# A change to a kernel

A Trainium2 kernel in raw Bass. Each change is traced through the code before it is run; then its result is given, and at the end why.

## The inputs

From the reference program:

~~~python
kernel_name = 'mk_xattn_ffn_d2_seqx_r4_75a13c'
~~~

The reference program's inputs, by name, type and shape:

~~~text
x: float32 [4, 512, 512]
itok_BxS_13_99985: int32 [4, 512]
ctx_2048: float32 [4, 512, 512]
L0_ffn_norm_w: float32 [512]
L0_ffn_w_gv: float32 [4096, 512]
L0_ffn_w_out: float32 [512, 2048]
L1_xattn_Wq: float32 [512, 512]
L1_xattn_Wg: float32 [512, 512]
L1_xattn_bg: float32 [512]
L1_xattn_Wkv: float32 [1024, 512]
L1_xattn_Wo: float32 [512, 512]
L1_ffn_gate_w: float32 [16, 512]
L1_ffn_w_gate: float32 [16, 512, 352]
L1_ffn_w_up: float32 [16, 512, 352]
L1_ffn_w_down: float32 [16, 352, 512]
L1_ffn_sw_gate: float32 [512, 704]
L1_ffn_sw_up: float32 [512, 704]
L1_ffn_sw_down: float32 [704, 512]
~~~

## The kernel

This version passes the check below. Parts that the changes do not touch are left out, as marked.

~~~python
from contextlib import ExitStack
import itertools
import numpy as np
import concourse.bass as bass
from concourse import mybir
fp32, f32r, bf16, i32 = mybir.dt.float32, mybir.dt.float32r, mybir.dt.bfloat16, mybir.dt.int32
ALU, ACT, AX = mybir.AluOpType, mybir.ActivationFunctionType, mybir.AxisListType
P = 128
B, S, D = 4, 512, 512
T = B * S
TT = T // P
KD = D // P
# ... lines 13 to 17 left out
HID = 2048
QB = 127.0
MAGIC = 12582912.0
HEADS = 16
HD = D // HEADS
# ... lines 23 to 43 left out
def constants(nc, g, ctx):
    def sb(name, shape, dt):
        return ctx.enter_context(nc.sbuf_tensor(name, shape, dt))
    g.bank = [ctx.enter_context(nc.psum_tensor(f"bank{n}", [P, 512], fp32)) for n in range(8)]
# ... lines 48 to 69 left out
    def sem(name):
        made.append(nc.alloc_semaphore(name=f"{stage}_{name}"))
        return made[-1]
# ... lines 73 to 87 left out
def front_experts0(nc, g, io):
    ctx = ExitStack()
    with ctx:
        sem = semaphores(nc, ctx, "f")
        BATCHES = B - 1
        TILES = BATCHES * 4
        CHUNKS, RING, HALF = 24, 3, KD // 2
        VW = P + 2
        NH = P // HD
        SW = P + NH
# ... lines 98 to 101 left out
        summ = low.take("summ", [P, KD, SW], fp32)
        summ_h, summ_l = [low.take(n, [P, KD * SW], f32r) for n in ("summ_h", "summ_l")]
# ... lines 104 to 145 left out
        s = {n: sem(n) for n in (
            "idle_ready made_step made tok_in ctx_hi ctx_lo c0_hi c0_lo wk_hi wk_lo wv_hi wv_lo mask_ready counted hot_ready sorted_ready idx_ready route_step "
            "k_ready v_ready kneg_ready kexp_ready kf_ready k_hi k_lo v_hi v_lo ones_ready kv_used "
            "bd_ready summ_taken summ_ready summ_hi summ_lo summ_out wsum_ready wtot_ready wall_ready scales_ready winv_ready").split()}
# ... lines 150 to 154 left out
        stats_ready, mv_ready, var_ready, rstd_ready, shift_ready, xn_ready = [
            sem(n) for n in "stats_ready mv_ready var_ready rstd_ready shift_ready xn_ready".split()]
        xT_ready, x_hi, x_lo, a_ready, sil_ready, mid_ready = [sem(n) for n in "xT_ready x_hi x_lo a_ready sil_ready mid_ready".split()]
        mT_ready, m_hi, m_lo, y_ready, y_added = [sem(n) for n in "mT_ready m_hi m_lo y_ready y_added".split()]
# ... lines 159 to 179 left out
        with nc.Block() as block:
# ... lines 181 to 224 left out
            def _(gp):
# ... lines 226 to 252 left out
                def store(b):
                    for part, (ready, mine) in enumerate((("summ_hi", summ_h), ("summ_lo", summ_l))):
                        gp.wait_ge(s[ready], b + 1)
                        gp.dma_start(g.summ_dram[b, part, :, :], f(mine[:, :])).then_inc(s["summ_out"], 16)
# ... lines 257 to 270 left out
                for n in range(2):
                    ins = gp.memset(f(v_h[n][:, :, P:VW]), 1.0)
                ins.then_inc(s["ones_ready"], 1)
# ... lines 274 to 292 left out
            def _(act):
                def split_ctx(b):
                    act.wait_ge(ctx_in[b % 2], (b + 1) // 2 * 16)
                    act.activation(g.ctx_h[:, b, :], ctx_raw[b % 2][:, :], ACT.Copy).then_inc(s["ctx_hi"], 1)
                def split_summary(b):
# ... lines 298 to 300 left out
                    act.activation(summ_h[:, :], summ[:, :, :].rearrange("p k n -> p (k n)"), ACT.Copy).then_inc(s["summ_hi"], 1)
# ... lines 302 to 311 left out
                def split_x(t):
# ... lines 313 to 315 left out
                    act.activation(x_h[t % 2][:, :, :].rearrange("p k n -> p (k n)"), xbank_of(t)[:, :], ACT.Copy).then_inc(x_hi, 1)
# ... lines 317 to 321 left out
                def split_mid(t):
# ... lines 323 to 325 left out
                    act.activation(m_h[:, :, :].rearrange("p k n -> p (k n)"), mbank[t % 2][:, :], ACT.Copy).then_inc(m_hi, 1)
# ... lines 327 to 330 left out
                def context_tile(t):
                    act.wait_ge(c0_in[t], 16)
                    act.activation(g.ctx_h[:, 0, tile(t)], ctx_raw[0][:, tile(t)], ACT.Copy).then_inc(s["c0_hi"], 1)
                context_tile(0)
                for k in range(KD):
                    act.wait_ge(wk_in[k], 16)
                    act.activation(wkv_h[:, k, 0:D], wkv_raw[:, k, 0:D], ACT.Copy).then_inc(s["wk_hi"], 1)
                for k in range(KD):
                    act.wait_ge(wv_in[k], 16)
                    act.activation(wkv_h[:, k, D:2 * D], wkv_raw[:, k, D:2 * D], ACT.Copy).then_inc(s["wv_hi"], 1)
# ... lines 341 to 343 left out
                for n in range(TILES):
# ... lines 345 to 347 left out
                    if n == TILES - 1:
                        act.wait_ge(s["kf_ready"], n + 1)
                        act.activation(k_h[n % 2][:, :], kf[n % 2][:, :], ACT.Copy).then_inc(s["k_hi"], 1)
# ... lines 351 to 353 left out
                    act.activation(v_h[n % 2][:, :, 0:P], vbank[n % 2][:, :].rearrange("p (k n) -> p k n", n=P), ACT.Copy).then_inc(s["v_hi"], 1)
                    if n < TILES - 1:
                        act.wait_ge(s["kf_ready"], n + 1)
                        act.activation(k_h[n % 2][:, :], kf[n % 2][:, :], ACT.Copy).then_inc(s["k_hi"], 1)
# ... lines 358 to 365 left out
                def quantise(c):
                    out = 0 if c < 16 else 1
                    mine = wraw[(CHUNKS + c) % RING]
                    ready, count = in_ring(CHUNKS + c)
                    act.wait_ge(ready, count)
                    act.activation(mine[:, :], mine[:, :], ACT.Copy, bias=MAGIC, scale=winv[:, out:out + 1]).then_inc(w_round, 1)
                    act.wait_ge(w_round, c + 1)
                    act.activation(g.w3[:, c * 1024:(c + 1) * 1024], mine[:, :], ACT.Sign, bias=less_magic[:, 0:1]).then_inc(w_done, 1)
# ... lines 374 to 400 left out
            def _(pe):
                def project(n):
# ... lines 403 to 405 left out
                    for half, bank, free, ready in ((0, kbank, "kf_ready", "k_ready"), (1, vbank, "v_lo", "v_ready")):
                        if n >= 2:
                            pe.wait_ge(s[free], n - 1)
                        for k in range(KD):
                            if n == 0:
                                pe.wait_ge(s[("wk_lo", "wv_lo")[half]], k + 1)
                            col = t * D + k * P
                            last = mm3(pe, bank[n % 2][:, :], [x[:, b, col:col + P] for x in (g.ctx_h, g.ctx_l)],
                                       [x[:, k, half * D:(half + 1) * D] for x in (wkv_h, wkv_l)], k == 0, k == KD - 1)
# ... lines 415 to 489 left out
                def kept_tile(t, half, out):
                    for k in range(KD):
                        mm3(pe, out[:, :], [x[:, B - 1, t * D + k * P:t * D + (k + 1) * P] for x in (g.ctx_h, g.ctx_l)],
                            [x[:, k, half * D:(half + 1) * D] for x in (wkv_h, wkv_l)], k == 0, k == KD - 1)
# ... lines 494 to 533 left out
            def _(v):
                n_step = [0]
                def then(ins):
                    n_step[0] += 1
                    ins.then_inc(s["route_step"], 1)
# ... lines 539 to 587 left out
                def take_summary(b):
# ... lines 589 to 593 left out
                    for c in range(KD - 1):
                        v.tensor_tensor(summ[:, c, 0:P], bd_bank[c][:, 0:P], g.headmask[:, :], ALU.mult)
                        v.tensor_tensor(summ_more[:, c, :], bd_bank[c][:, VW:VW + P], g.headmask[:, :], ALU.mult)
                        v.tensor_tensor(summ[:, c, P:SW], heads, bd_bank[c][:, P:P + 1].to_broadcast([P, NH]), ALU.mult)
                    last = bd_bank[0][:, VW + P:2 * VW + P]
                    v.tensor_tensor(summ[:, KD - 1, 0:P], last[:, 0:P], g.headmask[:, :], ALU.mult)
                    v.tensor_tensor(summ[:, KD - 1, P:SW], heads, last[:, P:P + 1].to_broadcast([P, NH]), ALU.mult).then_inc(s["summ_taken"], 1)
# ... lines 601 to 722 left out
def ffn0_to_experts1(nc, g, io):
    ctx = ExitStack()
    with ctx:
        sem = semaphores(nc, ctx, "m")
        HALF = HID // 2
        NH = P // HD
        SW = P + NH
# ... lines 730 to 756 left out
        dz, z = low.take("a1_dz", [P, HEADS], fp32), low.take("a1_z", [P, HEADS], fp32)
# ... lines 758 to 761 left out
        summ = after_wq.take("a1_summ", [P, KD, 2, SW], f32r)
# ... lines 763 to 766 left out
        e = sg
        after_h2 = Cursor(nc, wide)
        raw_g, raw_o = [after_h2.take(f"a1_raw_{n}", [P, KD * D], fp32) for n in "go"]
        q_second = Cursor(nc, wide).take("a1_q_second", [P, 2, KD * S], f32r)
        work = Cursor(nc, wide_q).take("a1_work", [P, 4 * D], fp32)
        att = [work[:, u * D:(u + 1) * D] for u in range(2)]
        a_xn = [work[:, (2 + u) * D:(3 + u) * D] for u in range(2)]
        after_xn = Cursor(nc, turned_rows)
        bias_rows, th = after_xn.take("a1_bias_rows", [P, D], fp32), after_xn.take("a1_th", [P, D], fp32)
        after_w3 = Cursor(nc, g.w3_at)
        wq, wg, wo = [[after_w3.take(f"a1_{n}_{part}", [P, KD, D], f32r) for part in "hl"] for n in ("wq", "wg", "wo")]
        raw = raw_q, raw_g, raw_o
        a_q = [[x[:, part, :] for part in range(2)] for x in (q_first, q_second)]
        places = {"rows": g.rows_at, "q_first": ffn_rows, "e": g.rows_at + 4 * TT * D, "q_second": wide, "smalls": smalls, "raw_q": raw_q_at,
                  "wq": g.w3_at, "wg": g.w3_at + 8 * KD * D, "wo": g.w3_at + 16 * KD * D}
        stage = shared_experts1(nc, g, io, lambda name: sem(f"s_{name}"), places)
        shared_pieces = stage["pieces"]
        VW = P + 2
        WHOLE = KD * S
        assert g.kept_at == g.rows_at + 2 * 4 * D and g.kept_at + 2 * 8 * KD * D == ffn_rows
        ctx3 = [x[:, B - 1, :] for x in (g.ctx_h, g.ctx_l)]
        early = Cursor(nc, g.xT_at)
        kexp, kf = early.some(2, "c_kexp", [P, D], fp32), early.some(2, "c_kf", [P, D], fp32)
        k_h, k_l = early.some(2, "c_k_h", [P, D], f32r), early.some(2, "c_k_l", [P, D], f32r)
        v_h = early.some(2, "c_v_h", [P, KD, VW], f32r)
        assert early.at <= g.ctx_at + 4 * (B - 1) * WHOLE
        early = Cursor(nc, g.ctx_at + 4 * B * WHOLE)
        v_l = early.some(2, "c_v_l", [P, KD, P], f32r)
        c_summ = early.take("c_summ", [P, KD, SW], fp32)
        c_summ_h, c_summ_l = [early.take(f"c_summ_{n}", [P, KD * SW], f32r) for n in "hl"]
        assert early.at <= g.ctx_at + 4 * (2 * B - 1) * WHOLE
        kbank, cvbank, bd_bank = g.kept_kbank, g.kept_vbank, g.bank[4:6]
        CT = S // P
        K_KEPT, V_KEPT = 2, 1
        feature_in, neg_ready, exp_ready, feature_ready, feature_hi, feature_lo = [
            sem(n) for n in "feature_in neg_ready exp_ready feature_ready feature_hi feature_lo".split()]
        ones_ready, cv_ready, v_hi, v_lo, kv_used = [sem(n) for n in "ones_ready cv_ready v_hi v_lo kv_used".split()]
        summ_ready, summ_hi, summ_lo, summ_out = [sem(n) for n in "summ_ready summ_hi summ_lo summ_out".split()]
        norm_in = sem("norm_in")
        x_in = [sem(f"x_in{u}") for u in range(3)]
        stats_ready, mv_ready, h_ready, am_ready, inv_ready = [sem(n) for n in "stats_ready mv_ready h_ready am_ready inv_ready".split()]
        pool_pre, scaled_rows, norm_ready, amax_ready, qs_ready = [sem(n) for n in "pool_pre scaled_rows norm_ready amax_ready qs_ready".split()]
        rows_ready, h_scaled, q_ready, qT_ready, qT_copied = [sem(n) for n in "rows_ready h_scaled q_ready qT_ready qT_copied".split()]
        g_ready, v_ready, sg_ready, h2_ready = [sem(n) for n in "g_ready v_ready sg_ready h2_ready".split()]
        am2_ready, amax2_ready, qs2_ready, deq2_ready = [sem(n) for n in "am2_ready amax2_ready qs2_ready deq2_ready".split()]
        h2_scaled, q2_low, q2_high, q2T_ready, q2T_copied = [sem(n) for n in "h2_scaled q2_low q2_high q2T_ready q2T_copied".split()]
        o_ready, x2_ready, stats2_ready, mv2_ready, pool_post, shift2_ready = [
            sem(n) for n in "o_ready x2_ready stats2_ready mv2_ready pool_post shift2_ready".split()]
        xn_ready, xT_ready, x_hi, x_lo = [sem(n) for n in "xn_ready xT_ready x_hi x_lo".split()]
        w_in = [sem(f"{n}_in") for n in ("wq", "wg", "wo")]
        w_hi, w_lo = sem("w_hi"), sem("w_lo")
# ... lines 818 to 824 stand in the diff
        l_ready, l_copied = [sem(n) for n in "l_ready l_copied".split()]
        xn_out, x3_out, x3_late = [sem(f"xn_out{u}") for u in range(2)], sem("x3_out"), sem("x3_late")
        EARLY = 3 * TT // 4
        TURNED = (1, 2)
        lT = e[1][0:2 * E1, :]
        ROUTED = 4 + 2 * len(TURNED)
        def logits_at(s):
            return s if s < 4 else ROUTED + s - 4 * (B - 1)
        def turned_at(b):
            return 4 + 2 * (b - 1)
        vbank, gbank, tbank, obank, sbank = g.bank[0:2], g.bank[2:4], [x[:, :].bitcast(bf16) for x in g.bank[4:6]], g.bank[6], g.bank[7]
        sbank_b = sbank[:, :].bitcast(bf16)
        nbank, qbank, a_gbank, abank, a_obank, xbank, lbank = g.bank[0:2], g.bank[2], g.bank[3], g.bank[4], g.bank[5], g.bank[6], g.bank[7]
        first_q = [g.bank[2], g.bank[3], g.bank[0], g.bank[1]]
        w_out = g.w3[:, KD * 2 * HID:].rearrange("p (k n) -> p k n", n=D)
        def w_gv(k, col):
            return g.w3[:, k * 2 * HID + col:k * 2 * HID + col + 512]
        def have(t):
            return 0 <= t < TT
        def tokens(t):
            return slice(t * P, (t + 1) * P)
        def half(n):
            return slice(n * HALF, (n + 1) * HALF)
        def q_of(n):
            return first_q[n] if n < KD else abank if n == KD + 1 else qbank
        with nc.Block() as block:
            @block.sync
            def _(sp):
                shared = stage["sync"](sp)
                pieces_loaded = {n: () for n in range(TT)} | {11: (0, 1, 2), 12: (3, 4), 13: (5, 6), 14: (7, 8), 15: (9,)}
                def summaries(b):
                    for part in range(2):
                        sp.dma_start(f(summ[:, :, part, :]), g.summ_dram[b, part, :, :].rearrange("p (k n) -> p k n", n=SW)).then_inc(summ_in, 16)
                def weights(n, src):
                    sp.dma_start(raw[n][:, :], src.rearrange("p k n -> p (k n)")).then_inc(w_in[n], 16)
                sp.dma_start(norm_b[:, :], io["norm_w"][0, :].partition_broadcast(P)).then_inc(norm_in, 16)
                for part, (ready, mine) in enumerate(((summ_hi, c_summ_h), (summ_lo, c_summ_l))):
                    sp.wait_ge(ready, 1)
                    sp.dma_start(g.summ_dram[B - 1, part, :, :], f(mine[:, :])).then_inc(summ_out, 16)
                weights(0, io["wq"])
                sp.dma_start(r_raw[:, :, :], io["router"]).then_inc(r_in, 16)
                sp.wait_ge(norm_in, 16)
                sp.wait_ge(summ_out, 32)
                sp.wait_ge(q2_low, TT - 1)
                sp.wait_ge(q2_high, TT - 1)
                weights(1, io["wg"])
                sp.wait_ge(w_lo, FIRST[1])
                summaries(0)
                sp.wait_ge(q2_low, TT)
                sp.wait_ge(q2_high, TT)
                weights(2, io["wo"])
                sp.wait_ge(xT_ready, TT - 1)
                sp.dma_start(bias_rows[:, :], io["bg"][0, :].partition_broadcast(P)).then_inc(bias_in, 16)
                for s in range(TT):
                    if s in (2, 6, 10):
                        sp.wait_ge(n_ready, s + 2)
# ... lines 881 to 885 left out
                    if s == 11:
                        sp.wait_ge(n_ready, EARLY)
# ... lines 888 to 895 left out
            def _(gp):
                shared = stage["gpsimd"](gp)
                n_pre, n_post = [0], [0]
                def then_pre(ins):
                    n_pre[0] += 1
                    ins.then_inc(pool_pre, 1)
                    gp.wait_ge(pool_pre, n_pre[0])
                def then_post(ins):
                    n_post[0] += 1
                    ins.then_inc(pool_post, 1)
# ... lines 906 to 944 left out
                for t in range(2):
                    ins = gp.memset(f(v_h[t][:, :, P:VW]), 1.0)
                ins.then_inc(ones_ready, 1)
# ... lines 948 to 981 left out
            def _(act):
                shared = stage["scalar"](act)
                def context(t):
# ... lines 985 to 990 left out
                    act.activation(v_h[t % 2][:, :, 0:P], cvbank[t % 2][:, :].rearrange("p (k n) -> p k n", n=P), ACT.Copy).then_inc(v_hi, 1)
                    act.wait_ge(feature_ready, t + 1)
                    act.activation(k_h[t % 2][:, :], kf[t % 2][:, :], ACT.Copy).then_inc(feature_hi, 1)
                def quantise(t):
                    act.wait_ge(qs_ready, t + 1)
                    act.wait_ge(am_ready, t + 1)
                    act.activation(h[t % 2][:, :], h[t % 2][:, :], ACT.Copy, bias=MAGIC, scale=qs[t % 3][:, 0:1]).then_inc(h_scaled, 1)
# ... lines 998 to 1001 left out
                def copy_qT(t):
                    act.wait_ge(qT_ready, t + 1)
                    act.activation(qT[t % 2][:, :], sbank_b[:, 0:D], ACT.Copy).then_inc(qT_copied, 1)
# ... lines 1005 to 1010 left out
                    act.activation(sg[c % 2][:, :], gbank[c % 2][:, :], ACT.Silu, scale=deq[t % 3][:, 0:1]).then_inc(sg_ready, 1)
                def scale2(t, n):
                    act.wait_ge(qs2_ready, t + 1)
                    act.activation(h2[t % 2][:, half(n)], h2[t % 2][:, half(n)], ACT.Copy, bias=MAGIC, scale=qs2[t % 3][:, 0:1]).then_inc(h2_scaled, 1)
                def high(t):
                    act.wait_ge(h2_scaled, 2 * t + 2)
                    if t:
                        act.wait_ge(q2T_ready, 2 * t)
                    act.activation(q2[:, half(1)], h2[t % 2][:, half(1)], ACT.Copy, bias=-MAGIC).then_inc(q2_high, 1)
                def copy_q2T(t, n):
                    act.wait_ge(q2T_ready, 2 * t + n + 1)
                    if t:
                        act.wait_ge(o_ready, t)
                    act.activation(q2T[:, half(n)], tbank[n][:, :], ACT.Copy).then_inc(q2T_copied, 1)
                def normalise(t):
                    act.wait_ge(shift2_ready, t + 1)
                    if t >= 2:
                        act.wait_ge(xT_ready, t - 1)
                    act.activation(xn[t % 2][:, :], g.rows[:, t, :], ACT.Identity, bias=shift2[t % 3][:, 0:1], scale=rstd2[t % 3][:, 0:1]).then_inc(xn_ready, 1)
                def split_x(t):
                    act.wait_ge(xT_ready, t + 1)
                    if t == 0:
                        act.wait_ge(summ_out, 32)
                    act.activation(g.xT_h[:, :, tokens(t)], sbank[:, :].rearrange("p (k n) -> p k n", n=P), ACT.Copy).then_inc(x_hi, 1)
                def split_w(n, k):
                    w = (wq, wg, wo)[n]
                    if k == 0:
                        act.wait_ge(w_in[n], 16)
                        if n == 0:
                            act.wait_ge(v_ready, 4 * TT)
                        if n == 2:
                            act.wait_ge(o_ready, TT)
                    act.activation(w[0][:, k, :], raw[n][:, k * D:(k + 1) * D], ACT.Copy).then_inc(w_hi, 1)
                def phi(n):
                    act.wait_ge(feature_in, CT - K_KEPT + n + 1)
                    if n >= 2:
                        act.wait_ge(feature_lo, CT + n - 1)
                    act.activation(e[n % 2][:, :], q_of(n)[:, :], ACT.Relu, scale=-1.0).then_inc(neg_ready, 1)
                    act.wait_ge(neg_ready, CT + n + 1)
                    act.activation(e[n % 2][:, :], e[n % 2][:, :], ACT.Exp, scale=-1.0).then_inc(exp_ready, 1)
                def split_q(n):
                    b, c = n // KD, n % KD
                    act.wait_ge(feature_ready, CT + n + 1)
                    if b == 1 and c == 0:
                        act.wait_ge(w_lo, FIRST["r"])
                    if b >= 2 and c == 0:
                        act.wait_ge(n_ready, 4 * (b - 1))
                    act.activation(a_q[b % 2][0][:, c * S:(c + 1) * S], e[n % 2][:, :], ACT.Copy).then_inc(feature_hi, 1)
                def tanh(s):
                    act.wait_ge(biased, s + 1)
                    act.activation(th[:, :], th[:, :], ACT.Tanh, scale=0.5).then_inc(th_ready, 1)
# ... lines 1062 to 1067 stand in the diff
                def turned_logits(b):
                    act.wait_ge(l_ready, turned_at(b) + 1)
                    act.wait_ge(feature_lo, CT + TT)
                    act.activation(lT, lbank[0:2 * E1, :], ACT.Copy).then_inc(l_copied, 1)
                def batch_logits(b):
                    act.wait_ge(l_ready, turned_at(b) + 2)
                    act.activation(g.logits[:, 4 * b:4 * b + 4, :], lbank[:, 0:4 * 2 * E1].rearrange("p (t n) -> p t n", n=2 * E1), ACT.Copy).then_inc(l_copied, 1)
                def logits(s):
                    act.wait_ge(l_ready, logits_at(s) + 1)
                    act.activation(g.logits[:, s, :], lbank[:, 0:2 * E1], ACT.Copy).then_inc(l_copied, 1)
                def query_weights():
                    for k in range(KD):
                        split_w(0, k)
                def query(n):
                    phi(n)
                    split_q(n)
                act.wait_ge(ones_ready, 1)
                context(0)
                context(1)
                quantise(0)
                context(2)
                copy_qT(0)
                residual(0)
                context(3)
                quantise(1)
                act.activation(first_silu[:, :], g.zeros[:, 0:1], ACT.Silu)
                residual(1)
                for i in range(TT):
                    if have(i - 2):
                        copy_q2T(i - 2, 0)
                    silu(i, 0)
                    if i == 0:
                        silu(0, 1)
                        act.wait_ge(summ_ready, 1)
                        act.activation(c_summ_h[:, :], c_summ[:, :, :].rearrange("p k n -> p (k n)"), ACT.Copy).then_inc(summ_hi, 1)
                        copy_qT(1)
                        silu(0, 2)
                        quantise(2)
                        silu(0, 3)
                        residual(2)
                        continue
                    if have(i - 3):
                        split_x(i - 3)
                    if have(i - 2):
                        copy_q2T(i - 2, 1)
                    if i > 1 and have(i + 1):
                        quantise(i + 1)
                    silu(i, 1)
                    if have(i - 1):
                        scale2(i - 1, 0)
                        scale2(i - 1, 1)
                    if i == 1:
                        silu(1, 2)
                    high(i - 1)
                    if have(i + 1):
                        copy_qT(i + 1)
                    if i == 1:
                        silu(1, 3)
                    if have(i + 2):
                        residual(i + 2)
                    if i > 1:
                        silu(i, 2)
                        silu(i, 3)
                    if have(i - 2):
                        normalise(i - 2)
                copy_q2T(TT - 2, 0)
                copy_q2T(TT - 2, 1)
                query_weights()
                split_x(TT - 3)
                scale2(TT - 1, 0)
                scale2(TT - 1, 1)
                high(TT - 1)
                copy_q2T(TT - 1, 0)
                copy_q2T(TT - 1, 1)
                normalise(TT - 2)
                query(0)
                phi(1)
                split_x(TT - 2)
                split_q(1)
                for k in range(KD):
                    split_w(1, k)
                phi(2)
                normalise(TT - 1)
                split_q(2)
                query(3)
                split_w(2, 0)
                split_w(2, 1)
                phi(4)
                split_x(TT - 1)
# ... lines 1157 to 1168 stand in the diff
                    if s == 1:
                        tanh(1)
                    if s + KD + 1 < TT:
                        query(s + KD + 1)
                    elif s + 1 < TT:
                        tanh(s + 1)
                    if s >= 2:
                        a_split_x(s - 2)
                    if s and s + KD + 1 < TT:
                        tanh(s + 1)
                    if s in (10, 14):
                        turned_logits(s // 4 - 1)
                    if s in (11, 15):
                        batch_logits(s // 4 - 1)
                    if s >= 3 and (s - 3) // 4 not in TURNED:
                        logits(s - 3)
                split_att(TT - 1)
                act.wait_ge(gate_ready, TT)
                shared["split_w"](2 * (TT - 1 - EARLY) - 2)
                shared["split_w"](2 * (TT - 1 - EARLY) - 1)
                act.wait_ge(x3_out, 16 * EARLY)
                shared["activate"](0)
                shared["split_w"](6)
                shared["split_w"](7)
                a_split_x(TT - 2)
                logits(TT - 3)
                shared["activate"](1)
                act.wait_ge(ao_ready, TT)
                shared["split_w"](8)
                shared["split_w"](9)
                a_split_x(TT - 1)
                logits(TT - 2)
                shared["activate"](2)
                act.wait_ge(feature_lo, CT + TT)
                shared["split_w"](10)
                shared["split_w"](11)
                logits(TT - 1)
                shared["softmax"]()
                shared["split_w"](12)
                shared["activate"](3)
                shared["split_w"](13)
                shared["split_w"](14)
                act.wait_ge(x3_late, 16 * (TT - EARLY))
                shared["activate"](4)
                shared["split_w"](15)
                shared["split_w"](16)
                shared["activate"](5)
                for n in range(SFT, B * SFT):
                    shared["activate"](n)
                shared["body"]()
            @block.tensor
            def _(pe):
                shared = stage["tensor"](pe)
                def keys_values(t):
                    for half, bank, free, ready, kept in ((0, kbank, feature_ready, feature_in, K_KEPT), (1, cvbank, v_lo, cv_ready, V_KEPT)):
# ... lines 1224 to 1227 left out
                        for k in range(KD):
                            last = mm3(pe, bank[t % 2][:, :], [x[:, t * D + k * P:t * D + (k + 1) * P] for x in ctx3],
                                       [x[:, k, half * D:(half + 1) * D] for x in (g.wkv_h, g.wkv_l)], k == 0, k == KD - 1)
# ... lines 1231 to 1250 left out
                def expand(t, c):
# ... lines 1252 to 1258 left out
                    for bank, col, ready in ((gbank, HID, g_ready), (vbank, 0, v_ready)):
                        for k in range(KD):
                            ins = pe.matmul(bank[c % 2][:, :], qT[t % 2][:, k * P:(k + 1) * P], w_gv(k, col + c * 512), start=(k == 0), stop=(k == KD - 1))
                        ins.then_inc(ready, 1)
                def turn_q2(t):
                    for n, ready in enumerate((q2_low, q2_high)):
# ... lines 1265 to 1269 left out
                        for k in range(8):
                            col = (8 * n + k) * P
                            ins = pe.transpose(tbank[n][:, k * P:(k + 1) * P], q2[:, col:col + P], g.ident_b[:, :])
                        ins.then_inc(q2T_ready, 1)
                def contract(t):
                    if t:
                        pe.wait_ge(x2_ready, t)
                    for k in range(HID // P):
                        if k % 8 == 0:
                            pe.wait_ge(q2T_copied, 2 * t + k // 8 + 1)
                        ins = pe.matmul(obank[:, :], q2T[:, k * P:(k + 1) * P], w_out[:, k, :], start=(k == 0), stop=(k == HID // P - 1))
                    ins.then_inc(o_ready, 1)
                def turn_x(t):
# ... lines 1283 to 1286 left out
                    for k in range(KD):
                        ins = pe.transpose(sbank[:, k * P:(k + 1) * P], xn[t % 2][:, k * P:(k + 1) * P], g.ident[:, :])
                    ins.then_inc(xT_ready, 1)
# ... lines 1290 to 1301 left out
                def gate(s):
# ... lines 1303 to 1310 left out
                    last.then_inc(gate_ready, 1)
                def attend(s):
# ... lines 1313 to 1316 left out
                    if s:
                        pe.wait_ge(nz_ready, 2 * s)
                    for c in range(KD):
                        high, low = [x[:, c * S + t * P:c * S + (t + 1) * P] for x in a_q[b % 2]]
                        bank = nbank[c // 2]
                        if c % 2 == 0:
                            pe.matmul(bank[:, 0:2 * SW], high, summ[:, c, :, :].rearrange("p a n -> p (a n)"), start=True, stop=False)
                            pe.matmul(bank[:, 0:SW], low, summ[:, c, 0, :], start=False, stop=False)
                        else:
                            last = mm3(pe, bank[:, 2 * SW:3 * SW], (high, low), [summ[:, c, part, :] for part in range(2)], False, True)
                    last.then_inc(n_ready, 1)
                def turn_att(s):
# ... lines 1329 to 1333 left out
                    for k in range(KD):
                        last = pe.transpose(abank[:, k * P:(k + 1) * P], att[s % 2][:, k * P:(k + 1) * P], g.ident[:, :])
                    last.then_inc(aT_ready, 1)
# ... lines 1337 to 1440 left out
                pe.wait_ge(nz_ready, 2 * TT)
                pe.wait_ge(th_ready, TT)
# ... lines 1443 to 1454 left out
            def _(v):
# ... lines 1456 to 1473 left out
                def summary():
                    v.wait_ge(kv_used, 4)
                    hm = g.headmask[:, :].unsqueeze(1).to_broadcast([P, KD // 2, P])
                    heads = g.headmask[:, 0:P:HD].unsqueeze(1).to_broadcast([P, KD // 2, NH])
                    for half in range(2):
                        both = bd_bank[half][:, 0:KD // 2 * VW].rearrange("p (k n) -> p k n", n=VW)
                        mine = c_summ[:, half * KD // 2:(half + 1) * KD // 2, :]
                        v.tensor_tensor(mine[:, :, 0:P], both[:, :, 0:P], hm, ALU.mult)
                        ins = v.tensor_tensor(mine[:, :, P:SW], heads, both[:, :, P:P + 1].to_broadcast([P, KD // 2, NH]), ALU.mult)
                    ins.then_inc(summ_ready, 1)
# ... lines 1484 to 1516 left out
                    v.wait_ge(v_ready, n + 1)
                    v.wait_ge(sg_ready, n + 1)
                    if t >= 2 and c == 0:
                        v.wait_ge(q2_high, t - 1)
                        v.wait_ge(q2_low, t - 1)
                    v.scalar_tensor_tensor(out=h2[t % 2][:, c * 512:(c + 1) * 512], in0=vbank[c % 2][:, :], scalar=deq[t % 3][:, 0:1],
                                           in1=sg[c % 2][:, :], op0=ALU.mult, op1=ALU.mult).then_inc(h2_ready, 1)
                def reach(t):
                    v.wait_ge(h2_ready, 4 * t + 4)
                    if t >= 2:
                        v.wait_ge(amax2_ready, t - 1)
                    v.tensor_reduce(am2[t % 2][:, :], h2[t % 2][:, :], AX.X, ALU.max, apply_absolute_value=True).then_inc(am2_ready, 1)
                def steps2(t):
                    u = t % 3
                    v.wait_ge(am2_ready, t + 1)
                    if t >= 3:
                        v.wait_ge(deq2_ready, t - 2)
                    v.tensor_scalar(amax2[u][:, :], am2[t % 2][:, :], 1e-5, 1.0 / QB, ALU.max, ALU.mult).then_inc(amax2_ready, 1)
                    v.wait_ge(amax2_ready, t + 1)
                    v.reciprocal(qs2[u][:, :], amax2[u][:, :]).then_inc(qs2_ready, 1)
                def low(t):
                    v.wait_ge(h2_scaled, 2 * t + 1)
                    if t:
                        v.wait_ge(q2T_ready, 2 * t - 1)
                    v.tensor_scalar(q2[:, half(0)], h2[t % 2][:, half(0)], MAGIC, None, ALU.subtract).then_inc(q2_low, 1)
                def residual(t):
                    u = t % 3
                    v.wait_ge(o_ready, t + 1)
                    v.wait_ge(deq2_ready, t + 1)
                    v.wait_ge(rows_ready, t + 1)
                    v.scalar_tensor_tensor(out=g.rows[:, t, :], in0=obank[:, :], scalar=deq2[u][:, 0:1], in1=g.rows[:, t, :], op0=ALU.mult, op1=ALU.add).then_inc(x2_ready, 1)
                    v.wait_ge(x2_ready, t + 1)
                    v.bn_stats(stats2[u][:, :], g.rows[:, t, :]).then_inc(stats2_ready, 1)
                    v.wait_ge(stats2_ready, t + 1)
                    if t >= 3:
                        v.wait_ge(shift2_ready, t - 2)
                    v.bn_aggr(mv2[u][:, :], stats2[u][:, :]).then_inc(mv2_ready, 1)
                def split_x(t):
                    v.wait_ge(x_hi, t + 1)
                    if t == 0:
                        v.wait_ge(summ_out, 32)
                    v.tensor_tensor(g.xT_l[:, :, tokens(t)], sbank[:, :].rearrange("p (k n) -> p k n", n=P), f(g.xT_h[:, :, tokens(t)]), ALU.subtract).then_inc(x_lo, 1)
                def split_w(n, k):
                    w = (wq, wg, wo)[n]
                    v.wait_ge(w_hi, FIRST[n] + k + 1)
                    v.tensor_tensor(w[1][:, k, :], raw[n][:, k * D:(k + 1) * D], f(w[0][:, k, :]), ALU.subtract).then_inc(w_lo, 1)
                def phi(n):
                    v.wait_ge(exp_ready, CT + n + 1)
                    v.scalar_tensor_tensor(out=e[n % 2][:, :], in0=q_of(n)[:, :], scalar=0.0, in1=e[n % 2][:, :],
                                           op0=ALU.max, op1=ALU.add).then_inc(feature_ready, 1)
                def split_q(n):
                    b, c = n // KD, n % KD
                    v.wait_ge(feature_hi, CT + n + 1)
                    v.tensor_tensor(a_q[b % 2][1][:, c * S:(c + 1) * S], e[n % 2][:, :], f(a_q[b % 2][0][:, c * S:(c + 1) * S]), ALU.subtract).then_inc(feature_lo, 1)
                def a_weigh(s):
                    v.wait_ge(n_ready, s + 1)
                    if s >= 2:
# ... lines 1574 to 1591 stand in the diff
                        c = 2 * half + 1
                        v.tensor_tensor(mine[:, c * P:(c + 1) * P].rearrange("p (h d) -> p h d", d=HD), x[:, 2 * SW:2 * SW + P].rearrange("p (h d) -> p h d", d=HD),
                                        z[:, c * NH:(c + 1) * NH].unsqueeze(2).to_broadcast([P, NH, HD]), ALU.mult).then_inc(nz_ready, 1)
                    merged = mine.rearrange("p (k h d) -> p k h d", h=NH, d=HD)[:, 0:KD:2, :, :]
                    v.tensor_tensor(merged, merged, z[:, :].rearrange("p (k h) -> p k h", h=NH)[:, 0:KD:2, :].unsqueeze(3).to_broadcast([P, 2, NH, HD]),
                                    ALU.mult).then_inc(scaled, 1)
                    v.wait_ge(nz_ready, 2 * s + 2)
                    v.wait_ge(scaled, s + 1)
                    v.wait_ge(th_ready, s + 1)
                    v.scalar_tensor_tensor(out=mine[:, :], in0=th[:, :], scalar=1.0, in1=mine[:, :],
                                           op0=ALU.add, op1=ALU.mult).then_inc(att_ready, 1)
                def bias(s):
                    v.wait_ge(gate_ready, s + 1)
                    if s == 0:
                        v.wait_ge(bias_in, 16)
                    else:
                        v.wait_ge(att_ready, s)
                    v.tensor_tensor(th[:, :], a_gbank[:, :], bias_rows[:, :], ALU.add).then_inc(biased, 1)
                def split_att(s):
                    v.wait_ge(aT_hi, s + 1)
                    v.tensor_tensor(aT[1][:, :, :].rearrange("p k n -> p (k n)"), abank[:, :], f(aT[0][:, :, :].rearrange("p k n -> p (k n)")), ALU.subtract).then_inc(aT_lo, 1)
                def a_statistics(s):
                    v.wait_ge(ao_ready, s + 1)
                    v.tensor_tensor(g.rows[:, s, :], a_obank[:, :], g.rows[:, s, :], ALU.add).then_inc(x3_ready, 1)
                    v.wait_ge(x3_ready, s + 1)
                    v.bn_stats(a_stats[:, :], g.rows[:, s, :]).then_inc(astats_ready, 1)
                    v.wait_ge(astats_ready, s + 1)
                    v.bn_aggr(a_mv[:, :], a_stats[:, :]).then_inc(amv_ready, 1)
                    v.wait_ge(amv_ready, s + 1)
                    v.tensor_scalar(a_var[:, :], a_mv[:, 1:2], LN_EPS, None, ALU.add).then_inc(avar_ready, 1)
                def a_normalise(s):
                    v.wait_ge(arstd_ready, s + 1)
                    if s >= 2:
                        v.wait_ge(xn_out[s % 2], 16 * (s // 2))
                    v.tensor_scalar(a_xn[s % 2][:, :], g.rows[:, s, :], a_mv[:, 0:1], a_rstd[:, :], ALU.subtract, ALU.mult).then_inc(xn_ready, 1)
                def a_split_x(s):
                    v.wait_ge(x_hi, TT + s + 1)
                    v.tensor_tensor(g.xT_l[:, :, tokens(s)], xbank[:, :].rearrange("p (k n) -> p k n", n=P), f(g.xT_h[:, :, tokens(s)]), ALU.subtract).then_inc(x_lo, 1)
                def query(n):
                    phi(n)
                    split_q(n)
                negative(0)
                features(0)
                v.wait_ge(norm_in, 16)
                statistics(0)
                weigh(0)
                negative(1)
                features(1)
                invert(0)
                statistics(1)
                weigh(1)
# ... lines 1643 to 1741 left out
def shared_experts1(nc, g, io, sem, at):
# ... lines 1743 to 1747 left out
    after_wq, after_wg, after_wo, after_rows, after_q, after_e, after_aT, after_scores = [
        Cursor(nc, at[n]) for n in "wq wg wo rows q_first e raw_q q_second".split()]
# ... lines 1750 to 1766 left out
    prob, mask, eq, cum, order, wn, tot, inc, tile = [
        after_scores.take(f"s1_{n}", [P, TT, E1], fp32) for n in "prob mask eq cum order wn tot inc tile".split()]
# ... lines 1769 to 1784 left out
    for u, where in enumerate((after_routing, after_xT)):
# ... lines 1786 to 1789 left out
    e_wg, e_wu = [[[where.take(f"e1_{n}_{part}{u}", [P, KD * FF], f32r) for part in "hl"] for u, where in enumerate((after_w, after_xT))]
# ... lines 1791 to 1800 left out
    step, shifted, exp_ready, mask_ready, counted, hot_ready, slots_ready = [
        sem(n) for n in "step shifted exp_ready mask_ready counted hot_ready slots_ready".split()]
# ... lines 1803 to 1806 left out
    g_ready, u_ready, sil_ready, mid_ready, m_hi, m_lo, o_ready, res_ready = [
        sem(n) for n in "g_ready u_ready sil_ready mid_ready m_hi m_lo o_ready res_ready".split()]
    e_raw_in, e_arrived, e_xT_ready, e_x_hi, e_x_lo = sem2("e_raw_in"), sem2("e_arrived"), sem2("e_xT_ready"), sem2("e_x_hi"), sem2("e_x_lo")
    e_w_hi, e_w_lo = [sem2(f"e_w_hi_{n}") for n in "gud"], [sem2(f"e_w_lo_{n}") for n in "gud"]
    gu_ready, e_sil_ready, e_mid_ready, e_m_hi, e_m_lo = [sem(f"e_{n}") for n in "gu_ready sil_ready mid_ready m_hi m_lo".split()]
# ... lines 1812 to 1820 left out
    LEFT, RIGHT = slice(0, P - SLAST), slice(P - SLAST, P)
# ... lines 1822 to 1934 left out
    def scalar(act):
        def split_w(n):
            _, _, whole, parts = piece(n)
            act.wait_ge(raw_in[n % 3], 16 * (n // 3 + 1))
            act.activation(parts[0], whole, ACT.Copy).then_inc(w_hi, 1)
# ... lines 1940 to 1942 left out
        def activate_shared(n):
# ... lines 1944 to 1950 left out
            ins = act.activation(m[0][r, c, :], mid[n % 2][r, :], ACT.Copy)
            if c == SFT - 1:
                ins = act.activation(m[0][LEFT, c, :], mid[n % 2][r, :], ACT.Copy)
            ins.then_inc(m_hi, 1)
        def e_split_w(e, part):
# ... lines 1956 to 1959 left out
            if part < 2:
                e_raw, w = ((raw_g, e_wg), (raw_u, e_wu))[part]
                act.activation(w[u][0][:, :], e_raw[u][:, :], ACT.Copy).then_inc(e_w_hi[part][u], 1)
            else:
                act.activation(e_wd[u][0][:, 0:2, :], raw_d[u][:, 0:2, :], ACT.Copy)
                act.activation(e_wd[u][0][0:FLAST, 2, :], raw_d[u][0:FLAST, 2, :], ACT.Copy).then_inc(e_w_hi[2][u], 1)
        def split_x(e):
# ... lines 1967 to 1970 left out
            for t in range(2):
                ins = act.activation(e_xT[u][0][:, :, t * P:(t + 1) * P], xbank[t][:, :].rearrange("p (k n) -> p k n", n=P), ACT.Copy)
            ins.then_inc(e_x_hi[u], 1)
        def activate(e, c):
# ... lines 1975 to 1981 left out
            act.activation(e_m[u][0][0:r, c, :], e_mid[n][0:r, :], ACT.Copy).then_inc(e_m_hi, 1)
        def body():
# ... lines 1984 to 1990 left out
            def turn(i):
                for u in range(2):
# ... lines 1993 to 2001 left out
                    for t in range(2):
                        act.wait_ge(e_o_ready[u], i * 2 + (t + 1))
                        act.activation(e_y[t][u][:, :], e_obank[u][t][:, :], ACT.Copy, scale=g.slot_weight[:, bass.ds(i * 4 + (2 * u + t), 1)]).then_inc(e_y_ready[u], 1)
            turns(act, turn)
        return {"split_w": split_w, "softmax": softmax, "activate": activate_shared, "body": body}
    def tensor(pe):
# ... lines 2008 to 2024 left out
        def contract(b):
            if b == 0:
                pe.wait_ge(w_lo, PIECES)
            for t in range(4):
# ... lines 2029 to 2032 left out
                for c in range(SFT):
                    if t == 0:
                        pe.wait_ge(m_lo, b * SFT + c + 1)
                    mine, out = [x[:, c, t * P:(t + 1) * P] for x in m], obank[t % 2][:, :]
                    if c < SFT - 1:
                        mm3(pe, out, mine, [x[:, :] for x in wd[c]], c == 0, False)
                    else:
                        pe.matmul(out, mine[0], wd[c][0][:, :], start=False, stop=False)
                        last = pe.matmul(out, mine[1], wd[c][0][:, :], start=False, stop=True)
# ... lines 2042 to 2068 left out
        def e_expand(e, c):
# ... lines 2070 to 2077 left out
            for half, w in enumerate((e_wg[u], e_wu[u])):
                if c == 0:
                    pe.wait_ge(e_w_lo[half][u], i + 1)
                for k in range(KD):
                    last = mm3(pe, hbank[n][0:r, half * CAP:(half + 1) * CAP], [x[:, k * FF + c * P:k * FF + c * P + r] for x in w],
# ... lines 2083 to 2117 left out
    def vector(v):
        n_step = [0]
        def then(ins):
            n_step[0] += 1
            ins.then_inc(step, 1)
# ... lines 2123 to 2239 left out
        def product_rows_low(n, between):
            product(n)
            for t, step in enumerate(between):
# ... lines 2243 to 2294 left out
        def split_x(e):
# ... lines 2296 to 2299 left out
            for t in range(2):
                ins = v.tensor_tensor(e_xT[u][1][:, :, t * P:(t + 1) * P], xbank[t][:, :].rearrange("p (k n) -> p k n", n=P),
                                      f(e_xT[u][0][:, :, t * P:(t + 1) * P]), ALU.subtract)
            ins.then_inc(e_x_lo[u], 1)
# ... lines 2304 to 2409 left out
~~~

## The check

Each version is built for the chip and then run in the instruction-level simulator with its race detector on. The run must end, and the outputs must be finite and agree with the reference within bounds. A version can fail by a data race, a semaphore race, a deadlock, NaN or inf, wrong values, a read of memory that it has not written, or a refusal by the build. The simulator fills memory that was never written with NaN and refuses most reads of bytes that still belong to an earlier tile.

## Change 1, to the kernel above

~~~diff
--- before.py
+++ after.py
@@ -818,7 +818,7 @@
         bias_in, biased, r_in = [sem(n) for n in "bias_in biased r_in".split()]
         FIRST = {0: 0, 1: KD, 2: 2 * KD, "r": 3 * KD}
         summ_in = sem("summ_in")
-        gate_ready, th_ready, n_ready, dz_ready, z_ready, nz_ready, scaled = [sem(n) for n in "gate_ready th_ready n_ready dz_ready z_ready nz_ready scaled".split()]
+        gate_ready, th_ready, n_ready, dz_ready, z_ready, nz_ready, low_copied, scaled = [sem(n) for n in "gate_ready th_ready n_ready dz_ready z_ready nz_ready low_copied scaled".split()]
         att_ready, aT_ready, aT_hi, aT_lo = [sem(n) for n in "att_ready aT_ready aT_hi aT_lo".split()]
         ao_ready, x3_ready, astats_ready, amv_ready, avar_ready, arstd_ready = [
             sem(n) for n in "ao_ready x3_ready astats_ready amv_ready avar_ready arstd_ready".split()]
@@ -1062,6 +1062,15 @@
                 def split_att(s):
                     act.wait_ge(aT_ready, s + 1)
                     act.activation(aT[0][:, :, :].rearrange("p k n -> p (k n)"), abank[:, :], ACT.Copy).then_inc(aT_hi, 1)
+                def copy_low(s):
+                    act.wait_ge(n_ready, s + 1)
+                    if s:
+                        act.wait_ge(scaled, s)
+                    if s >= 2:
+                        act.wait_ge(aT_ready, s - 1)
+                    for half, x in enumerate(nbank):
+                        act.activation(att[s % 2][:, 2 * half * P:(2 * half + 1) * P], x[:, SW:SW + P], ACT.Copy)
+                        act.activation(dz[:, 2 * half * NH:(2 * half + 1) * NH], x[:, SW + P:2 * SW], ACT.Copy).then_inc(low_copied, 1)
                 def a_split_x(s):
                     act.wait_ge(xT_ready, TT + s + 1)
                     act.activation(g.xT_h[:, :, tokens(s)], xbank[:, :].rearrange("p (k n) -> p k n", n=P), ACT.Copy).then_inc(x_hi, 1)
@@ -1157,12 +1166,14 @@
                 split_w(2, 2)
                 split_w(2, 3)
                 tanh(0)
+                copy_low(0)
                 act.wait_ge(r_in, 16)
                 act.activation(r_hl[:, :, 0:E1], r_raw[:, :, :], ACT.Copy).then_inc(w_hi, 1)
                 split_q(4)
                 for s in range(TT):
                     if s:
                         split_att(s - 1)
+                        copy_low(s)
                     if s > EARLY + 1:
                         shared["split_w"](2 * (s - 1 - EARLY) - 2)
                         shared["split_w"](2 * (s - 1 - EARLY) - 1)
@@ -1574,18 +1585,15 @@
                         v.wait_ge(aT_ready, s - 1)
                     mine = att[s % 2]
                     for half, x in enumerate(nbank):
-                        v.tensor_copy(mine[:, 2 * half * P:(2 * half + 1) * P], x[:, SW:SW + P])
-                        v.tensor_copy(dz[:, 2 * half * NH:(2 * half + 1) * NH], x[:, SW + P:2 * SW])
-                        ins = v.tensor_copy(dz[:, (2 * half + 1) * NH:(2 * half + 2) * NH], x[:, 2 * SW + P:3 * SW])
-                    ins.then_inc(dz_ready, 1)
-                    v.wait_ge(dz_ready, 3 * s + 1)
+                        v.tensor_copy(dz[:, (2 * half + 1) * NH:(2 * half + 2) * NH], x[:, 2 * SW + P:3 * SW])
+                    v.wait_ge(low_copied, 2 * s + 2)
                     for half, x in enumerate(nbank):
                         v.tensor_tensor(mine[:, 2 * half * P:(2 * half + 1) * P], x[:, 0:P], mine[:, 2 * half * P:(2 * half + 1) * P], ALU.add)
                         ins = v.tensor_tensor(dz[:, 2 * half * NH:(2 * half + 1) * NH], x[:, P:SW], dz[:, 2 * half * NH:(2 * half + 1) * NH], ALU.add)
                     ins.then_inc(dz_ready, 1)
-                    v.wait_ge(dz_ready, 3 * s + 2)
+                    v.wait_ge(dz_ready, 2 * s + 1)
                     v.tensor_scalar(dz[:, :], dz[:, :], ATT_EPS, 2.0, ALU.add, ALU.mult).then_inc(dz_ready, 1)
-                    v.wait_ge(dz_ready, 3 * s + 3)
+                    v.wait_ge(dz_ready, 2 * s + 2)
                     v.reciprocal(z[:, :], dz[:, :]).then_inc(z_ready, 1)
                     v.wait_ge(z_ready, s + 1)
                     for half, x in enumerate(nbank):
~~~

### Trace

1. The diff, hunk by hunk.
 - Hunk 1 allocates one more semaphore, `low_copied`.
 - Hunk 2 adds ACT `copy_low(s)`. It reads `nbank[0]` and `nbank[1]` (PSUM banks 0 and 1) at columns `SW:2*SW`. It writes the even blocks of `att[s % 2]` and of `dz`, and gives two increments of `low_copied` per trip.
 - Hunk 3 calls `copy_low(0)` after `tanh(0)`, and `copy_low(s)` after `split_att(s - 1)`.
 - Hunk 4 edits the vector `a_weigh`. The copies of the even blocks go, the copies of the odd `dz` blocks stay without an increment, `low_copied` is awaited, and `dz_ready` falls from three to two per trip.

2. Shapes. HD = 32 and NH = 4, so SW = 132. The ACT sources are columns 132:260 and 260:264 of each bank, all fp32. The destinations are `att` columns 0:128 and 256:384, and `dz` columns 0:4 and 8:12. The vector's odd copies read columns 392:396 and write `dz` 4:8 and 12:16. A bank is 512 fp32 wide, so every operand is in bounds. ScalarE may read PSUM and write SBUF, so the operands are legal.

3. Do the counts of `low_copied` agree? At s=0 two increments give 2, and the wait is `2 * s + 2` = 2. At s=7 the total is 16 and the wait is 16. At s=15 it is 32 and 32. Each increment sits on the `dz` activation, which follows the `att` activation in the strict FIFO of ACT. Only ACT increments it. The counts close.

4. Do the counts of `dz_ready` agree? The adds raise it to 1 at s=0 and the wait is 1. The `tensor_scalar` raises it to 2 and the wait is 2. At s=15 the values are 31 and 32, awaited as 31 and 32. The odd copies carry no increment, but they stand before the adds in the same vector FIFO, and `v.wait_ge(dz_ready, 2 * s + 1)` stands on the last add. The `tensor_scalar` over all of `dz` therefore reads finished odd blocks.

5. Can ACT overwrite `dz` too early? The readers of trip s-1 are the adds, `tensor_scalar` and `reciprocal`. The increment of `scaled` at s-1 follows `v.wait_ge(z_ready, s)` of that trip. `act.wait_ge(scaled, s)` closes the reuse. In the same trip ACT and the vector write disjoint blocks, and the adds wait for `low_copied`.

6. Can ACT overwrite `att[s % 2]` too early? At s=2 the reader is `turn_att(0)`, and `act.wait_ge(aT_ready, s - 1)` asks for 1. At s=15 it asks for 14, which is `turn_att(13)`. The transposes waited for the vector's writes, so those are covered. For s=0, `work` lies at `wide_q`, and the placement of its earlier tenants is left out. `n_ready` comes from PE, whose earlier contractions and transposes precede `attend(0)` in order, so tenants last read by PE are covered. No earlier reader outside that order is visible in the printed lines.

7. Can PE overwrite the banks while ACT reads them? `attend(s + 1)` waits for `nz_ready` at 2(s+1). Those increments come after the vector's `v.wait_ge(low_copied, 2 * s + 2)`. The ACT reads are finished by then, so this closes transitively.

8. Does the new ACT wait make a cycle? `copy_low(0)` needs `attend(0)`, which needs queries 0 to 3. ACT's part of these is issued by `query(0)`, `phi(1)`, `split_q(1)`, `phi(2)`, `split_q(2)` and `query(3)`, all earlier. For s=4, `attend(4)` needs queries 4 to 7. `split_q(4)` precedes the loop, and trips 0 to 2 issue 5 to 7. For s=8, queries 8 to 11 come from trips 3 to 6. For s=12, queries 12 to 15 come from trips 7 to 10. The PE loop order at lines 1337 to 1440 is left out.

9. What of summaries? SP at s=2 waits for `n_ready` 4 before the next summary, which `attend(4)` needs. `copy_low(3)` needs only `attend(3)`, so ACT does not stop `n_ready` from reaching 4. `split_att(3)` has `scaled` 4 behind it, so the `scaled` wait of `copy_low(4)` is already met. No cycle shows in the printed lines.

10. What orders the two engines inside one trip on banks 0 and 1? ACT starts at `act.wait_ge(n_ready, s + 1)` and reads `x[:, SW:SW + P]` and `x[:, SW + P:2 * SW]`. The vector starts at `v.wait_ge(n_ready, s + 1)` and reads `x[:, 2 * SW + P:3 * SW]` before `v.wait_ge(low_copied, 2 * s + 2)`. At s=0 both are released by the value 1. ACT's waits on `scaled` and `aT_ready` refer to earlier trips and do not name the current vector copies. The vector has no wait on ACT at that point. The reads of bank 0, and then of bank 1, are unordered on all 128 partitions.

11. Do disjoint columns save it? The Trainium skill, in "PSUM — Partial Sum Buffer", states that ScalarE and VectorE on the same bank and quadrant at once raise `PSUM_COLLISION`. It includes read against read and disjoint columns, and colliding readers mostly get wrong data. Columns 132:264 and 392:396 share a 2 KiB bank and all four quadrants. The suspicion does not close. The other readers of shared banks here, such as `split_att`, `phi` and `a_split_x`, make the vector wait for ACT's increment first. The reads of `x[:, 0:P]` and `x[:, P:SW]` stand after `low_copied` and are safe.

12. Is the semaphore legal and fresh? The visible names of this stage stay under the 256 on the core, of which some are reserved, though some allocations are left out. Each wait of `low_copied` is met only by counts from one in-order engine.

13. Weighing. Counts, SBUF reuse and bank reuse by PE all close, and no cycle is visible. The remaining fault is the unordered ACT and vector access to banks 0 and 1, present from s=0 in every trip. It counts as a PSUM bank conflict if the detector treats two reads as the chip does. If it looks only at pairs with a write, the values stay right and the version passes. The forecast is the bank conflict, with real doubt about read-against-read detection.

Verdict before the run: it fails with a data race (chance of passing: 42 in 100).

### Result

The version failed with a data race.

~~~text
PsumBankConflict: PSUM bank conflict (core 0): Activation READ(bank0) and the earlier DVE READ(bank0) both use PSUM bank 0, partitions 0-31, and nothing orders them: the earlier instruction is DVE instruction #610 and engine Activation is only synchronized with DVE instructions through #609.
Prior Instruction I-11637 : DVE TensorCopy wait:S[m_n_ready]>=1 out=[dt.float32@a1_dz_3752_set+4:[[16, 128], [1, 4]]] in=[dt.float32@bank0_set+392:[[512, 128], [1, 4]]] 
Current Instruction I-5795 : ACT Activation wait:S[m_n_ready]>=1 out=[dt.float32@a1_work_3764_set:[[2048, 128], [1, 128]]] in=[dt.float32@bank0_set+132:[[512, 128], [1, 128]], 0, 1, 0] func=ActivationFunctionType.Copy 
~~~

## Trying a fix

Steps 10 and 11 found it: DVE #610 reads bank0+392, ACT bank0+132, both released by `m_n_ready` >= 1; ACT knows DVE only through #609. The odd copies must follow `v.wait_ge(low_copied, 2 * s + 2)`, which keeps the even copies on ACT.

~~~diff
--- before.py
+++ after.py
@@ -1585,7 +1585,7 @@
                         v.wait_ge(aT_ready, s - 1)
                     mine = att[s % 2]
+                    v.wait_ge(low_copied, 2 * s + 2)
                     for half, x in enumerate(nbank):
                         v.tensor_copy(dz[:, (2 * half + 1) * NH:(2 * half + 2) * NH], x[:, 2 * SW + P:3 * SW])
-                    v.wait_ge(low_copied, 2 * s + 2)
                     for half, x in enumerate(nbank):
                         v.tensor_tensor(mine[:, 2 * half * P:(2 * half + 1) * P], x[:, 0:P], mine[:, 2 * half * P:(2 * half + 1) * P], ALU.add)
~~~

All vector reads of both banks in trip s now follow ACT's last read, and ACT's next reads follow `nz_ready` through PE and `n_ready`. Counts stay the same, and the odd copies still precede the adds that raise `dz_ready`. The remaining risks are a wait cycle through the left-out PE and vector order, or an earlier tenant of `att` or `dz` that ACT is not ordered after. Passing is likely. Chance of passing: 84 in 100.

The patched version passed the check.

The pass confirms that the order cures the reported conflict; the patched version was not run on a chip. It gives up the overlap of the odd copies with ACT's copies, and even bank 0's odd copy waits for both banks. ACT keeps the even copies. "The odd copies must follow" is too strong: ACT could instead wait for an increment on them. Neither feared risk, a cycle or an earlier tenant, showed in the simulator.

## Why change 1 failed

The rule comes from the message and from the Trainium skill's page "PSUM — Partial Sum Buffer": two engines on one bank and quadrant need an order, reads against reads included. Before the change the vector engine did all these reads of a trip, so no two engines met in them. On a chip, ScalarE and VectorE reads that overlap in time on one bank and quadrant raise `PSUM_COLLISION` (status 1004) and mostly return wrong data. This kernel was not run on one.

The trace in hindsight. The forecast of a bank conflict was right, and steps 10 and 11 decided it. The result settles the doubt of step 13: the checker does report two reads. Steps 6, 8 and 9 leaned on left-out lines (earlier tenants of `work`, the PE loop order, the loading of the summaries). The patched version keeps the same `copy_low` and PE code and ended, which supports them in the simulator only. The message shows only bank 0 at s=0; that bank 1 and later trips had the same fault follows from the code and no message showed it.

To carry over. When part of a PSUM evacuation moves to another engine, order the two engines' reads by bank and quadrant, even when the columns are disjoint and neither writes; a shared wait on the producer does not order them.
